# Ordering the reuse of the weight-splitting scratch: `split_wr` waits on ScalarE and VectorE in a two-stage attention and mixture-of-experts block

A Trainium2 kernel in raw Bass, reviewed for correctness before it was run.

## The reference

~~~python
import numpy as np
import jax
import jax.numpy as jnp
def _softmax(x, axis=-1):
    return jax.nn.softmax(x, axis=axis)
def _gelu(x):
    return jax.nn.gelu(x, approximate=True)
def _silu(x):
    return jax.nn.silu(x)
def _sigmoid(x):
    return jax.nn.sigmoid(x)
def _layernorm(x, axis=-1, eps=1e-05):
    m = jnp.mean(x, axis=axis, keepdims=True)
    v = jnp.var(x, axis=axis, keepdims=True)
    return (x - m) / jnp.sqrt(v + eps)
def _scatter_add(tgt, idx, src, axis=0):
    return tgt.at[idx].add(src)
def _segment_sum(src, seg, n):
    return jax.ops.segment_sum(src, seg, n)
kernel_name = 'mk_adaln_d1_jaxref_r8_327db2'
def setup_inputs(seed: int=0):
    np.random.seed(seed)
    _w = jnp.asarray
    def _L0_attn_setup():
        import jax, jax.numpy as jnp
        import numpy as np
        N_HEADS = 16
        PALACE_PERIOD = 8
        def _palace_mask(T, inter_palace_weight):
            idx = jnp.arange(T) % PALACE_PERIOD
            intra = idx[:, None] == idx[None, :]
            w = jax.nn.sigmoid(inter_palace_weight)
            return jnp.where(intra, jnp.float32(1.0), w)
        key = jax.random.key(seed)
        B, T, D = (2, 256, 128)
        x = jax.random.normal(key, (B, T, D), dtype=jnp.float32)
        inter_palace_weight = jnp.array(0.1, dtype=jnp.float32)
        return {'x': x, 'inter_palace_weight': inter_palace_weight}
    _L0_attn_in = _L0_attn_setup()
    def _L0_ffn_setup():
        import jax, jax.numpy as jnp
        import numpy as np
        B, L, D = (2, 256, 128)
        E = 15
        H = D * 1
        K = 3
        T = 1.0
        key = jax.random.key(seed)
        ks = jax.random.split(key, 12)
        s = 0.02
        return {'x': jax.random.normal(ks[0], (B, L, D), dtype=jnp.float32), 'router_W': jax.random.normal(ks[1], (D, E), dtype=jnp.float32) * s, 'router_b': jnp.zeros((E,), dtype=jnp.float32), 'sW1': jax.random.normal(ks[2], (D, H), dtype=jnp.float32) * s, 'sb1': jnp.zeros((H,), dtype=jnp.float32), 'sW2': jax.random.normal(ks[3], (H, D), dtype=jnp.float32) * s, 'sb2': jnp.zeros((D,), dtype=jnp.float32), 'eW1': jax.random.normal(ks[4], (E, D, H), dtype=jnp.float32) * s, 'eb1': jnp.zeros((E, H), dtype=jnp.float32), 'eW2': jax.random.normal(ks[5], (E, H, D), dtype=jnp.float32) * s, 'eb2': jnp.zeros((E, D), dtype=jnp.float32)}
    _L0_ffn_in = _L0_ffn_setup()
    _L0_c = _w((lambda *s: np.random.randn(*s).astype(np.float32) * 0.05)(2, 128))
    _L0_wmod = _w((lambda *s: np.random.randn(*s).astype(np.float32) * 0.05)(128, 6 * 128) * 128 ** (-0.5))
    _d = {'L0_attn_x': _L0_attn_in['x'], 'L0_attn_inter_palace_weight': _L0_attn_in['inter_palace_weight'], 'L0_ffn_router_W': _L0_ffn_in['router_W'], 'L0_ffn_router_b': _L0_ffn_in['router_b'], 'L0_ffn_sW1': _L0_ffn_in['sW1'], 'L0_ffn_sb1': _L0_ffn_in['sb1'], 'L0_ffn_sW2': _L0_ffn_in['sW2'], 'L0_ffn_sb2': _L0_ffn_in['sb2'], 'L0_ffn_eW1': _L0_ffn_in['eW1'], 'L0_ffn_eb1': _L0_ffn_in['eb1'], 'L0_ffn_eW2': _L0_ffn_in['eW2'], 'L0_ffn_eb2': _L0_ffn_in['eb2'], 'L0_c': _L0_c, 'L0_wmod': _L0_wmod}
    _x0 = _d['L0_attn_x']
    _d['L0_attn_x'] = jax.random.normal(jax.random.fold_in(jax.random.key(seed), 1), (2, 1024, 128), dtype=_x0.dtype)
    del _x0
    return _d
def reference(L0_attn_x, L0_attn_inter_palace_weight, L0_ffn_router_W, L0_ffn_router_b, L0_ffn_sW1, L0_ffn_sb1, L0_ffn_sW2, L0_ffn_sb2, L0_ffn_eW1, L0_ffn_eb1, L0_ffn_eW2, L0_ffn_eb2, L0_c, L0_wmod):
    def _L0_attn_ref(x, inter_palace_weight):
        import jax, jax.numpy as jnp
        import numpy as np
        N_HEADS = 16
        PALACE_PERIOD = 8
        def _palace_mask(T, inter_palace_weight):
            idx = jnp.arange(T) % PALACE_PERIOD
            intra = idx[:, None] == idx[None, :]
            w = jax.nn.sigmoid(inter_palace_weight)
            return jnp.where(intra, jnp.float32(1.0), w)
        B, T, D = x.shape
        H = N_HEADS
        hd = D // H
        scale = hd ** (-0.5)
        q = x.reshape(B, T, H, hd).transpose(0, 2, 1, 3)
        scores = jnp.einsum('bhqd,bhkd->bhqk', q, q) * scale
        m = _palace_mask(T, inter_palace_weight)
        attn = jax.nn.softmax(scores * m, axis=-1)
        out = jnp.einsum('bhqk,bhkd->bhqd', attn, q)
        return out.transpose(0, 2, 1, 3).reshape(B, T, D)
    def _L0_ffn_ref(x, router_W, router_b, sW1, sb1, sW2, sb2, eW1, eb1, eW2, eb2):
        import jax, jax.numpy as jnp
        import numpy as np
        B, L, D = (2, 256, 128)
        E = 15
        H = D * 1
        K = 3
        T = 1.0
        b, l, d = x.shape
        n = b * l
        xt = x.reshape(n, d)
        shared = jax.nn.relu(xt @ sW1 + sb1) @ sW2 + sb2
        logits = xt @ router_W + router_b
        probs = jax.nn.softmax(logits / T, axis=-1)
        top_p, top_i = jax.lax.top_k(probs, K)
        cw = jnp.zeros((n, E), dtype=probs.dtype)
        cw = cw.at[jnp.arange(n)[:, None], top_i].set(top_p)
        h = jax.nn.relu(jnp.einsum('nd,edh->neh', xt, eW1) + eb1)
        ye = jnp.einsum('neh,ehd->ned', h, eW2) + eb2
        routed = jnp.einsum('ned,ne->nd', ye, cw)
        return (shared + routed).reshape(b, l, d)
    x = L0_attn_x
    mod = (_silu(L0_c) @ L0_wmod).reshape(L0_c.shape[0], 6, 1, -1)
    sa, ca, ga, sb, cb, gb = (mod[:, 0], mod[:, 1], mod[:, 2], mod[:, 3], mod[:, 4], mod[:, 5])
    ga = (2 * (ga >= 0) - 1) * jnp.maximum(jnp.abs(ga), 0.25)
    gb = (2 * (gb >= 0) - 1) * jnp.maximum(jnp.abs(gb), 0.25)
    h = _layernorm(x, axis=-1) * (1 + ca) + sa
    x = x + ga * _L0_attn_ref(h, L0_attn_inter_palace_weight)
    h = _layernorm(x, axis=-1) * (1 + cb) + sb
    x = x + gb * _L0_ffn_ref(h, L0_ffn_router_W, L0_ffn_router_b, L0_ffn_sW1, L0_ffn_sb1, L0_ffn_sW2, L0_ffn_sb2, L0_ffn_eW1, L0_ffn_eb1, L0_ffn_eW2, L0_ffn_eb2)
    return x
_drawn_inputs = setup_inputs
def setup_inputs(seed=0):
    import zlib
    import numpy as np
    out = dict(_drawn_inputs(seed))
    spreads = {'L0_ffn_router_b': (0.0, 0.8),
     'L0_ffn_sb1': (0.0, 0.8),
     'L0_ffn_sb2': (0.0, 0.287),
     'L0_ffn_eb1': (0.0, 0.8),
     'L0_ffn_eb2': (0.0, 0.8)}
    factors = {'L0_ffn_router_W': 8.0,
     'L0_ffn_sW1': 7.359,
     'L0_ffn_sW2': 5.814,
     'L0_ffn_eW1': 8.0,
     'L0_ffn_eW2': 8.0}
    for name, (base, spread) in spreads.items():
        noise = np.random.default_rng([zlib.crc32(name.encode()), seed]).standard_normal(out[name].shape)
        drawn = base * np.exp(spread * noise) if base else spread * noise
        out[name] = jnp.asarray(drawn.astype(out[name].dtype))
    for name, factor in factors.items():
        out[name] = (out[name] * factor).astype(out[name].dtype)
    return out
~~~

## The kernel before

This version failed with a data race:

~~~text
RaceCondition: Single-core race (core 0)
WRITE(part) without proper synchronization with prior op READ(part) that updates split_wr to 16, but this WRITE only waited on split_wr >= 0. The prior op is SDMA packets on SWDGE queue 0 (qPoolDynamic) engines 0,1,2,3,4,5,6,7,8,9,10,11,12,13,14,15 (#12 on engine 0).
Prior Instruction I-547 :  PL DMACopy wait:S[split_ok]>=2 out=[dt.float32@w1_d_set:[[256, 128], [32768, 16], [1, 128]]] in=[dt.float32@part_set+2048:[[6144, 128], [128, 16], [1, 128]]] queue=qPoolDynamic mode=Copy oob_is_err=True cce_op=AluOpType.bypass single_packet=False ant_dge_precooked=False  update:S[split_wr]+=16
Current Instruction I-1294 : ACT Activation wait:S[filled]>=249 out=[dt.float32@part_set+3072:[[6144, 15], [1, 1024]]] in=[dt.float32@slot0_set:[[1024, 15], [1, 1024]], 0, 1, 0] func=ActivationFunctionType.Copy  update:S[cwT_ok]++1
~~~

Parts that the change does not touch are left out, as marked.

~~~python
from contextlib import ExitStack
import concourse.bass as bass
from concourse import mybir
F32 = mybir.dt.float32
F32R = mybir.dt.float32r
BF16 = mybir.dt.bfloat16
I32 = mybir.dt.int32
U32 = mybir.dt.uint32
ALU = mybir.AluOpType
ACT = mybir.ActivationFunctionType
AX = mybir.AxisListType
RMAX = bass.bass_isa.ReduceOp.max
B, T, D = 2, 1024, 128
H, HD = 16, 8
C = 8
M = T // C
E, K = 15, 3
NT = B * T
TILES = B * C
HG = B * H
G = 4
EPS = 1e-5
SCALE = HD ** -0.5
SAFE_EXPONENT = 60.0
ROUNDING = 1.001
PARTS = 3
ROWS = PARTS * PARTS * HD
KROWS = ROWS + PARTS
NG = HG // G
KEY_LOADS, QUERY_LOADS, SHIFT_LOADS = PARTS, 1, 2
STEPS = 2 * C
ITERS = HG // G // 2
SEC = G * C + 1
BODY = 2 * SEC
OUT_AT = 6
H2T_AT, LOGIT_AT, CWT_AT = 12, 20, SEC + 18
SLOTS = 3
CH = 512
HALVES = T // CH
FCH = T // CH
FALL = FCH * (E + 1)
UPB = 3
WARM_UP = 10
RING = 6
def adaln_block(nc, x, ipw, router_w, router_b, sw1, sb1, sw2, sb2, ew1, eb1, ew2, eb2, cvec, wmod, out,
                force_exact=True):
    ctx = ExitStack()
    with ctx:
        def sb(name, shape, dt=F32):
            return ctx.enter_context(nc.sbuf_tensor(name, shape, dt))
        def ps(name, shape):
            return ctx.enter_context(nc.psum_tensor(name, shape, F32))
        def sem(name):
            return ctx.enter_context(nc.semaphore(name))
# ... lines 55 to 115 left out
        with ExitStack() as operands:
            def operand(name, shape):
                return operands.enter_context(nc.sbuf_tensor(name, shape, BF16))
# ... lines 119 to 132 left out
        key_d = nc.dram_tensor("key_d", (NG, PARTS, HD, G, T), BF16, kind="Internal").ap()
        qry_d = nc.dram_tensor("qry_d", (NG, PARTS, HD, G, 2, T), BF16, kind="Internal").ap()
        shift_d = nc.dram_tensor("shift_d", (PARTS, HG, T), BF16, kind="Internal").ap()
        w2_d = nc.dram_tensor("w2_d", (E + 1, D, 2, D), F32, kind="Internal").ap()
        w1_d = nc.dram_tensor("w1_d", (E + 1, D, 2, D), F32, kind="Internal").ap()
        cw_d = nc.dram_tensor("cw_d", (B, E, T), F32, kind="Internal").ap()
# ... lines 139 to 191 left out
        split_ok = sem("split_ok")
        split_wr = sem("split_wr")
        ld_ws1 = sem("ld_ws1")
        ld_ws2 = sem("ld_ws2")
# ... lines 196 to 225 left out
        FIRST, MIDDLE, LAST = uses(first=True), uses(), uses(last=True)
# ... lines 227 to 243 left out
        OPND_LOADS = KEY_LOADS + QUERY_LOADS + SHIFT_LOADS
        PART_WRITES = 2 * PARTS
# ... lines 246 to 279 left out
        def _(sp):
# ... lines 281 to 361 left out
            with sp.Fori(1, ITERS) as it:
                for j in range(2):
                    sp.wait_ge(filled, BODY * it + SEC * (j + 1) - 1 - BODY)
                    load_group(it, j)
            sp.wait_ge(split_wr, 16 * 5)
            sp.dma_start(ws1[:], w1_d[E]).then_inc(ld_ws1, 16)
            for k in range(3):
# ... lines 369 to 405 left out
        def _(pool):
# ... lines 407 to 412 left out
            nc.gpsimd.iota(iota[:], [[1, E]], base=0, channel_multiplier=0,
                           allow_small_or_imprecise_dtypes=True).then_inc(consts, 1)
            for j in range(2):
                nc.gpsimd.memset(val[j][:], 0.0).then_inc(pool_seq, 1)
            pool.wait_ge(pool_seq, 3)
            for j in range(2):
                last = nc.gpsimd.memset(val[j][:, :, :, HD:HD + 1], 1.0)
            last.then_inc(consts, 1)
            for j in range(2):
                last = nc.gpsimd.memset(keys[j][:], 1.0)
            last.then_inc(consts, 1)
            def copy_values(it, j):
                at = 2 * G * HD * it + G * HD * j
                nc.gpsimd.tensor_copy(val[j][:, :, :, 0:HD],
                                      h_sb[:, :, bass.ds(at, G * HD)].rearrange("m c (d q) -> m c q d", q=G)
                                      ).then_inc(val_ok[j], 1)
            def modulate(b):
                pool.wait_ge(hT_mm, HALVES * (b + 1))
                h_b = h_sb[:, :, cols(b)]
                if b == 0:
                    third_part(0)
                nc.gpsimd.tensor_tensor(h_b, h_b, over_classes(mod[:, 1, cols(b)]), ALU.mult).then_inc(hmod_ok, 1)
                if b == 0:
                    third_part(1)
                pool.wait_ge(hmod_ok, 2 * b + 1)
                nc.gpsimd.tensor_tensor(h_b, h_b, over_classes(mod[:, 0, cols(b)]), ALU.add).then_inc(hmod_ok, 1)
            def third_part(half):
                at = slice(half * CH, (half + 1) * CH)
                pool.wait_ge(cut_a, 2 * half + 2)
                nc.gpsimd.tensor_tensor(part[:, 0, 2, 1, at], rem[:, 1, at], part[:, 0, 1, 1, at],
                                        ALU.subtract).then_inc(cut_p[0], 1)
            pool.wait_ge(ca1_ok, 1)
            modulate(0)
            pool.wait_ge(consts, 5)
            pool.wait_ge(hmod_ok, 2)
            for j in range(2):
                copy_values(0, j)
            pool.wait_ge(rest_go, 1)
            for p in range(PARTS):
                write_part(pool, 0, p, 1, NG // B, part_wr[0])
            modulate(1)
            for p in range(PARTS):
                write_part(pool, 1, p, 0, NG // B, part_wr[1])
            pool.wait_ge(hmod_ok, 4)
            pool.wait_ge(split_ok, 2)
            for s, w in enumerate((w1_hi, w1_raw)):
                pool.dma_start(w1_d[:, :, s].rearrange("e d h -> d e h"), w.rearrange("d (e h) -> d e h", h=D)
                             ).then_inc(split_wr, 16)
            pool.wait_ge(split_ok, 2 + HALVES + 1)
            pool.dma_start(w2_d[:, :, 1].rearrange("e d h -> d e h"), w2_raw.rearrange("d (e h) -> d e h", h=D)
                         ).then_inc(split_wr, 16)
            for half, w in enumerate(w2_hi):
                e = (E + 1) // 2 * half
                pool.dma_start(w2_d[e:e + (E + 1) // 2, :, 0].rearrange("e d h -> d e h"),
                             w[:].bitcast(F32).rearrange("d (e h) -> d e h", h=D)).then_inc(split_wr, 16)
            with pool.Fori(1, ITERS) as it:
                for j in range(2):
                    pool.wait_ge(pv_done, pv_count(it, -C if j == 0 else 0, HALVES - 1))
                    copy_values(it, j)
            for q in range(FCH):
                at = place(0, -1) + q
                pool.wait_ge(hid_ok, UPB + q + 1)
                nc.gpsimd.tensor_tensor(gat[:, at], hid[:, at], ones[:, 0:1].broadcast_to((128, CH)),
                                        ALU.mult).then_inc(gat_ok, 1)
            def weight(i, k):
                pool.wait_ge(row_ld[k], 16 * (i + 1))
                for q in range(FCH):
                    n, at = chunk(0, 3 * i + k + 1, q), place(0, k) + q
                    pool.wait_ge(hid_ok, UPB + n + 1)
                    pool.wait_ge(l2_done, n + 1)
                    nc.gpsimd.tensor_tensor(gat[:, at], hid[:, at], cwb[k][:, q * CH:(q + 1) * CH],
                                            ALU.mult).then_inc(gat_ok, 1)
            experts(pool, 0, 0, E // 3, weight)
            def low_part(m, at):
                pool.wait_ge(ghi_ok, FCH * m + 1)
                nc.gpsimd.tensor_tensor(gat_lo[:, at], gat[:, at], gat_hi[:, at].bitcast(F32),
                                        ALU.subtract).then_inc(glo_ok[0], 1)
            low_part(0, place(1, -1))
            experts(pool, 1, 0, E // 3, lambda i, k: low_part(3 * i + k + 1, place(1, k)))
        @block.scalar
        def _(act):
            act.sem_inc(hid_ok, UPB)
            act.wait_ge(ld_c, 32)
            nc.scalar.activation(sil[:, 0], cT[:], ACT.Exp, scale=-1.0).then_inc(act_exp, 1)
            nc.scalar.activation(wcol[:, 1:2], wcol[:, 0:1], ACT.Exp, scale=-1.0).then_inc(act_exp, 1)
            act.wait_ge(ld_wm, 16)
            nc.scalar.activation(grouped(wmp[:]), in_groups(wm[:, 0:2 * D]), ACT.Copy).then_inc(wmp_ok, 1)
            act.wait_ge(consts, 2)
            act.wait_ge(silu_ok, 1)
            for b in range(B):
                nc.scalar.activation(silb[:, b], ones[:], ACT.Copy, scale=sil[:, 3, b:b + 1]).then_inc(silb_ok, 1)
            act.wait_ge(mod_mm, 1)
            nc.scalar.activation(modT[:].rearrange("p k b -> p (k b)"), slot[2][:, CH:CH + 3 * B],
                                 ACT.Copy).then_inc(mod_ok, 1)
            nc.scalar.activation(mod[:, 0:2], acc[:, 0:CH], ACT.Copy).then_inc(mod_ok, 1)
            act.wait_ge(mod_mm, 2)
            nc.scalar.activation(mod[:, 2:4], acc[:, CH:T], ACT.Copy).then_inc(mod_ok, 1)
            nc.scalar.activation(mod[:, 4], slot[2][:, 0:B * D], ACT.Copy).then_inc(mod_ok, 1)
            act.wait_ge(aff_ok, 1)
            for b in range(B):
                for half in range(HALVES):
                    act.wait_ge(hT_mm, HALVES * b + half + 1)
                    at = slice(half * CH, (half + 1) * CH)
                    nc.scalar.activation(hT[:, b * T + half * CH:b * T + (half + 1) * CH], z_slot[b][:, at],
                                         ACT.Identity, bias=modT[:, 0, b:b + 1], scale=aff[:, 0, b:b + 1]
                                         ).then_inc(hT_ok, 1)
                    if b == 0:
                        nc.scalar.activation(hw[:, at], z_slot[b][:, at], ACT.Identity, bias=aff[:, 2, b:b + 1],
                                             scale=aff[:, 1, b:b + 1]).then_inc(hw_ok, 1)
                        act.wait_ge(hw_ok, half + 1)
                        nc.scalar.activation(part[:, b, 0, 1, at], hw[:, at], ACT.Copy).then_inc(cut_a, 1)
                        act.wait_ge(rem_ok, half + 1)
                        nc.scalar.activation(part[:, b, 1, 1, at], rem[:, 1, at], ACT.Copy).then_inc(cut_a, 1)
                if b == 0:
                    act.wait_ge(reach_ok, 1)
                    nc.scalar.activation(spart[:], spart1[:].unsqueeze(2).broadcast_to((128, PARTS, B * 128)),
                                         ACT.Copy).then_inc(spart_ok, 1)
                    act.wait_ge(spart_ok, 1)
                    write_shift(act)
            def h2_to_sbuf(b, src):
                nc.scalar.activation(hT[:, b * T:(b + 1) * T], src[:], ACT.Copy).then_inc(h2T_ok, 1)
            def exp_logits(b):
                act.wait_ge(lsub, b + 1)
                nc.scalar.activation(lg[:, b, 1], lg[:, b, 0], ACT.Exp).then_inc(lexp, 1)
            def weights_to_sbuf(b, src):
                nc.scalar.activation(cwT[:, b], src[0:E, :], ACT.Copy).then_inc(cwT_ok, 1)
            def exps(it, body):
                for r, (kind, j, c, q) in enumerate(body):
                    if kind in ("none", "turn", "logit"):
                        continue
                    act.wait_ge(filled, fill_count(it, r, body))
                    if kind == "h2T":
                        h2_to_sbuf(0, slot[r % SLOTS])
                    elif kind == "cwT":
                        weights_to_sbuf(0, slot[r % SLOTS])
                    else:
                        step = C * j + c
                        if q == 0 and not (body is FIRST and step < 2):
                            act.wait_ge(pv_done, pv_count(it, step - 1, HALVES - 1))
                        nc.scalar.activation(prob[c % 2][:, q, :], slot[r % SLOTS][:], ACT.Exp,
                                             scale=SCALE).then_inc(exp_done, 1)
                    if body is LAST and r == LOGIT_AT + 4:
                        exp_logits(0)
            exps(0, FIRST)
            with act.Fori(1, ITERS - 1) as it:
                exps(it, MIDDLE)
            exps(ITERS - 1, LAST)
            def hidden(b, m, at, bias):
                for q in range(FCH):
                    n = chunk(b, m, q)
                    act.wait_ge(l1_done, n + 1)
                    act.wait_ge(gat_ok, n + 1)
                    nc.scalar.activation(hid[:, at + q], up_bank[(at + q) % UPB], ACT.Relu,
                                         bias=bias).then_inc(hid_ok, 1)
            def gated(b):
                for q in range(FCH):
                    act.wait_ge(l2_done, RING + chunk(b, E, q) + 1)
                    nc.scalar.activation(hT[:, b * T + q * CH:b * T + (q + 1) * CH], sums[b][:, q * CH:(q + 1) * CH],
                                         ACT.Identity, bias=gbT[:, 3, b:b + 1], scale=gbT[:, 2, b:b + 1]
                                         ).then_inc(ffT_ok, 1)
            def to_f32r(b, i, k):
                act.wait_ge(w1_ld[k], 32 * (E // 3 * b + i + 1))
                nc.scalar.activation(w1r[k][:], w1[k][:], ACT.Copy).then_inc(w1_ok, 1)
            def routed(b, i, k):
                hidden(b, 3 * i + k + 1, place(b, k), b1[k][:])
                if b:
                    second_to_f32r(i, k)
                to_f32r(b, i + (k + 2) // 3, (k + 2) % 3)
            def second_to_f32r(i, k):
                act.wait_ge(w2_ld[k], 16 * (E // 3 + i + 1))
                nc.scalar.activation(w2r[k][:], w2s[k][:], ACT.Copy).then_inc(w2_ok, 1)
            act.wait_ge(ld_ws1, 16)
            nc.scalar.activation(ws1r[:], ws1[:], ACT.Copy).then_inc(ws1_ok, 1)
            to_f32r(0, 0, 0)
            to_f32r(0, 0, 1)
            hidden(0, 0, place(0, -1), bs1[:])
            def routed0(i, k):
                routed(0, i, k)
            experts(act, 0, 0, 2, routed0)
            routed0(2, 0)
            act.wait_ge(h2T_mm, 1)
            h2_to_sbuf(1, slot[2])
            routed0(2, 1)
            routed0(2, 2)
            routed0(3, 0)
            exp_logits(1)
            routed0(3, 1)
            routed0(3, 2)
            routed0(4, 0)
            act.wait_ge(cwT_mm, 1)
            weights_to_sbuf(1, slot[2])
            routed0(4, 1)
            routed0(4, 2)
            act.wait_ge(ld_ws2, 16)
            nc.scalar.activation(ws2r[:], ws2s[:], ACT.Copy).then_inc(w2_ok, 1)
            hidden(1, 0, place(1, -1), bs1[:])
            routed(1, 0, 0)
            gated(0)
            routed(1, 0, 1)
            routed(1, 0, 2)
            experts(act, 1, 1, E // 3 - 1, lambda i, k: routed(1, i, k))
            routed(1, E // 3 - 1, 0)
            for k in range(1, 3):
                hidden(1, E - 2 + k, place(1, k), b1[k][:])
                second_to_f32r(E // 3 - 1, k)
            gated(1)
        @block.vector
        def _(dve):
            seq = [0]
            v = nc.vector
            def link(ins):
                seq[0] += 1
                ins.then_inc(dve_seq, 1)
                dve.wait_ge(dve_seq, seq[0])
            dve.wait_ge(act_exp, 2)
            link(v.tensor_scalar(sil[:, 1], sil[:, 0], 1.0, None, ALU.add))
            link(v.reciprocal(sil[:, 2], sil[:, 1]))
            v.tensor_tensor(sil[:, 3], sil[:, 2], cT[:], ALU.mult).then_inc(silu_ok, 1)
            def moments(src, b, lo=0, hi=C):
                for c in range(lo, hi):
                    last = v.bn_stats(stats[:, b, c], src[:, c, cols(b)])
                return last
            def statistics(b):
                for c in range(C):
                    last = v.bn_aggr(mv[:, b, c], stats[:, b, c])
                link(last)
                var, y, t = rstd[:, b, 0], rstd[:, b, 1], rstd[:, b, 2]
                link(v.tensor_scalar(var, mv[:, b, :, 1], EPS, None, ALU.add))
                link(v.tensor_scalar(rint[:, b, 0], var.bitcast(I32), 1, None, ALU.logical_shift_right))
                link(v.tensor_scalar(rint[:, b, 1], rint[:, b, 0], -1.0, float(0x5F3759DF), ALU.mult, ALU.add))
                for guess in (rint[:, b, 1].bitcast(F32), y, y):
                    link(v.tensor_tensor(t, guess, guess, ALU.mult))
                    link(v.scalar_tensor_tensor(t, t, -0.5, var, ALU.mult, ALU.mult))
                    link(v.scalar_tensor_tensor(y, t, 1.5, guess, ALU.add, ALU.mult))
            def normalised(src, b, reorder=False, lo=0, hi=C):
                for c in range(lo, hi):
                    z_c, x_c = h_sb[:, c, cols(b)], src[:, c, cols(b)]
                    if reorder:
                        z_c, x_c = grouped(z_c), in_groups(x_c)
                    last = v.tensor_scalar(z_c, x_c, mv[:, b, c, 0:1],
                                           rstd[:, b, 1, c:c + 1], ALU.subtract, ALU.mult)
                return last
            def modulated(b, add_row, mul_row):
                h_b = h_sb[:, :, cols(b)]
                link(v.tensor_tensor(h_b, h_b, over_classes(mod[:, mul_row, cols(b)]), ALU.mult))
                return v.tensor_tensor(h_b, h_b, over_classes(mod[:, add_row, cols(b)]), ALU.add)
            def gate(dst, tmp):
                link(v.tensor_scalar(tmp, dst, -1.0, 0.25, ALU.mult, ALU.max))
                link(v.tensor_tensor(tmp, tmp, dst, ALU.max))
                link(v.tensor_scalar(dst, dst, 0.0, 2.0, ALU.is_ge, ALU.mult))
                link(v.scalar_tensor_tensor(dst, dst, -1.0, tmp, ALU.add, ALU.mult))
            def cut(b):
                for half in range(HALVES):
                    at = slice(half * CH, (half + 1) * CH)
                    src = hT[:, b * T + half * CH:b * T + (half + 1) * CH]
                    n = HALVES * b + half
                    dve.wait_ge(hT_ok, n + 1)
                    v.tensor_copy(part[:, b, 0, 0, at], src).then_inc(cut_v, 1)
                    if b:
                        link(v.tensor_scalar(hw[:, at], src, wcol[:, 2:3], None, ALU.mult))
                        link(v.tensor_copy(part[:, b, 0, 1, at], hw[:, at]))
                        dve.wait_ge(cut_p[0], half + 1)
                    elif half == 0:
                        link(moments(x_sb, 1, C // 2, C))
                    if b == 0:
                        dve.wait_ge(cut_a, 2 * n + 1)
                    v.tensor_tensor(rem[:, 1, at], hw[:, at], part[:, b, 0, 1, at], ALU.subtract).then_inc(rem_ok, 1)
                    dve.wait_ge(cut_v, 3 * n + 1)
                    link(v.tensor_tensor(rem[:, 0, at], src, part[:, b, 0, 0, at], ALU.subtract))
                    v.tensor_copy(part[:, b, 1, 0, at], rem[:, 0, at]).then_inc(cut_v, 1)
                    if b:
                        dve.wait_ge(rem_ok, n + 1)
                        link(v.tensor_copy(part[:, b, 1, 1, at], rem[:, 1, at]))
                    dve.wait_ge(cut_v, 3 * n + 2)
                    v.tensor_tensor(part[:, b, 2, 0, at], rem[:, 0, at], part[:, b, 1, 0, at],
                                    ALU.subtract).then_inc(cut_v, 1)
                    if b:
                        v.tensor_tensor(part[:, b, 2, 1, at], rem[:, 1, at], part[:, b, 1, 1, at],
                                        ALU.subtract).then_inc(cut_p[1], 1)
            dve.wait_ge(ld_x[0], 16)
            link(moments(x_sb, 0))
            statistics(0)
            link(v.tensor_scalar(wcol[:, 1:2], wcol[:, 1:2], 1.0, None, ALU.add))
            dve.wait_ge(mod_ok, 1)
            link(v.tensor_scalar(aff[:, 0], modT[:, 1], 1.0, None, ALU.add))
            link(v.reciprocal(wcol[:, 2:3], wcol[:, 1:2]))
            v.tensor_scalar(aff[:, 1], aff[:, 0], wcol[:, 2:3], None, ALU.mult)
            v.tensor_scalar(aff[:, 2], modT[:, 0], wcol[:, 2:3], None, ALU.mult).then_inc(aff_ok, 1)
            normalised(x_sb, 0, True, 0, C // 2).then_inc(z_ok, 1)
            normalised(x_sb, 0, True, C // 2, C).then_inc(z_ok, 1)
            dve.wait_ge(mod_ok, 2)
            v.tensor_scalar(mod[:, 1], mod[:, 1], 1.0, None, ALU.add).then_inc(ca1_ok, 1)
            dve.wait_ge(ld_x[1], 16)
            moments(x_sb, 1, 0, C // 2)
            cut(0)
            v.tensor_reduce(reach[:, 1:2], mod[:, 0], AX.X, ALU.max, apply_absolute_value=True)
            link(v.tensor_reduce(reach[:, 0:1], mod[:, 1], AX.X, ALU.max, apply_absolute_value=True))
            link(v.tensor_scalar(reach[:, 2:3], reach[:, 1:2], float(HD) ** 0.5, None, ALU.mult))
            link(v.scalar_tensor_tensor(reach[:, 3:4], reach[:, 0:1], float(D) ** 0.5, reach[:, 2:3], ALU.mult, ALU.add))
            link(v.scalar_tensor_tensor(reach[:, 4:5], reach[:, 3:4], -ROUNDING, reach[:, 3:4], ALU.mult, ALU.mult))
            limit = 1.0 if force_exact else -SAFE_EXPONENT / SCALE
            v.tensor_scalar(flag[:], reach[:, 4:5], limit, None, ALU.is_lt).then_inc(flag_ok, 1)
            link(v.tensor_copy(spart1[:, 0:1], reach[:, 4:5]))
            link(v.tensor_tensor(reach[:, 5:6], reach[:, 4:5], spart1[:, 0:1], ALU.subtract))
            link(v.tensor_copy(spart1[:, 1:2], reach[:, 5:6]))
            v.tensor_tensor(spart1[:, 2:3], reach[:, 5:6], spart1[:, 1:2], ALU.subtract).then_inc(reach_ok, 1)
            statistics(1)
            normalised(x_sb, 1, True, 0, C // 2).then_inc(z_ok, 1)
            normalised(x_sb, 1, True, C // 2, C).then_inc(z_ok, 1)
            cut(1)
            exact = exact_wanted(dve)
            with dve.If(exact > 0):
                dve.sem_inc(ex_max, C)
                with dve.Fori(0, NG) as n:
                    for u in range(G * C):
                        dve.wait_ge(ex_mm, G * C * n + u + 1)
                        v.reduce_max(shift[:].rearrange("p g c -> p (g c)")[:, bass.ds(G * C * n + u, 1)],
                                     slot[u % 2][:], AX.X, negate=True).then_inc(ex_max, 1)
                dve.wait_ge(shiftT_mm, 1)
                dve.wait_ge(shift_wr, 16)
                sT = acc[:, 0:B * 128]
                v.tensor_copy(spart[:, 0], sT).then_inc(ex_seq, 1)
                dve.wait_ge(ex_seq, 1)
                v.tensor_tensor(srem[:], sT, spart[:, 0], ALU.subtract).then_inc(ex_seq, 1)
                dve.wait_ge(ex_seq, 2)
                v.tensor_copy(spart[:, 1], srem[:]).then_inc(ex_seq, 1)
                dve.wait_ge(ex_seq, 3)
                v.tensor_tensor(spart[:, 2], srem[:], spart[:, 1], ALU.subtract).then_inc(spart_ok, 1)
            dve.wait_ge(mod_ok, 4)
            v.tensor_copy(gbT[:, 0], modT[:, 2])
            link(v.tensor_scalar(mod[:, 4], mod[:, 4], 1.0, None, ALU.add))
            gate(mod[:, 2], modt[:])
            gate(gbT[:, 0], gbT[:, 1])
            dve.wait_ge(ld_ffn, 96)
            link(v.tensor_copy(gbT[:, 2], gbT[:, 0]))
            link(v.tensor_scalar(gbT[:, 3], gbT[:, 0], b2c[:, 0:1], None, ALU.mult))
            def split_weights():
                dve.wait_ge(raw_ld, 64)
                v.tensor_copy(w1_hi.bitcast(F32R), w1_raw).then_inc(split_ok, 1)
                dve.wait_ge(split_ok, 1)
                v.tensor_tensor(w1_raw.bitcast(F32R), w1_raw, w1_hi, ALU.subtract).then_inc(split_ok, 1)
                for half, hi in enumerate(w2_hi):
                    v.tensor_copy(hi[:], w2_raw[:, half * T:(half + 1) * T]).then_inc(split_ok, 1)
                dve.wait_ge(split_ok, 2 + HALVES)
                for half, hi in enumerate(w2_hi):
                    raw = w2_raw[:, half * T:(half + 1) * T]
                    last = v.tensor_tensor(raw.bitcast(F32R), raw, hi[:].bitcast(F32), ALU.subtract)
                last.then_inc(split_ok, 1)
            def split_rows(b):
                src = hT[:, b * T:(b + 1) * T]
                dve.wait_ge(h2T_ok, b + 1)
                link(v.tensor_copy(hT_hi[b][:], src))
                v.tensor_tensor(hT_lo[b][:], src, hT_hi[b][:].bitcast(F32), ALU.subtract).then_inc(h2s_ok, 1)
            def take_sums(it, j):
                for half in range(HALVES):
                    dve.wait_ge(pv_done, pv_count(it, C * j, half))
                    v.tensor_copy(oT[:, half * CH:(half + 1) * CH],
                                  acc[:, half * CH:(half + 1) * CH]).then_inc(evac, 1)
            def divide(it, j, count, src):
                dve.wait_ge(filled, count)
                sums = src[:].rearrange("m (c q k) -> m c q k", c=C, q=G)
                link(v.reciprocal(rden[:], sums[:, :, :, HD]))
                at = G * HD * (2 * it + j - 1)
                v.tensor_tensor(attn[:, :, at:at + G * HD].rearrange("m c (q d) -> m c q d", q=G),
                                sums[:, :, :, 0:HD], rden[:].unsqueeze(3).broadcast_to((128, C, G, HD)),
                                ALU.mult).then_inc(norm_done, 1)
            def residual(b):
                a = attn[:, :, cols(b)]
                link(v.tensor_tensor(a, a, over_classes(mod[:, 2, cols(b)]), ALU.mult))
                link(v.tensor_tensor(a, a, x_sb[:, :, cols(b)], ALU.add))
            def route(b, src):
                def over_tiles(row):
                    return row.unsqueeze(1).broadcast_to((128, C, E))
                def over_experts(col):
                    return col.unsqueeze(2).broadcast_to((128, C, E))
                l0, l1, l2, l3 = (lg[:, b, k] for k in range(4))
                link(v.tensor_tensor(l0, src[:, 0:16 * C].rearrange("p (t e) -> p t e", e=16)[:, :, 0:E],
                                     over_tiles(rb[:]), ALU.add))
                link(v.reduce_max(lred[:, b, 0], l0, AX.X))
                v.tensor_tensor(l0, l0, over_experts(lred[:, b, 0]), ALU.subtract).then_inc(lsub, 1)
                dve.wait_ge(lexp, b + 1)
                link(v.tensor_reduce(lred[:, b, 1], l1, AX.X, ALU.add))
                link(v.reciprocal(lred[:, b, 2], lred[:, b, 1]))
                link(v.tensor_tensor(l0, l1, over_experts(lred[:, b, 2]), ALU.mult))
                for c in range(C):
                    last = v.max(top[:, b, c], l0[:, c])
                link(last)
                for c in range(C):
                    last = v.max_index(topi[:, b, c], top[:, b, c], l0[:, c])
                link(last)
                link(v.tensor_copy(topf[:, b], topi[:, b]))
                link(v.tensor_tensor(l1, over_tiles(iota[:]), over_experts(topf[:, b, :, 0]), ALU.is_equal))
                for k in range(1, K):
                    link(v.tensor_tensor(l2, over_tiles(iota[:]), over_experts(topf[:, b, :, k]), ALU.is_equal))
                    link(v.tensor_tensor(l1, l1, l2, ALU.add))
                v.tensor_tensor(l3, l0, l1, ALU.mult).then_inc(cw_ok, 1)
            for it in range(ITERS):
                body = FIRST if it == 0 else LAST if it == ITERS - 1 else MIDDLE
                for j in range(2):
                    if it + j == 0:
                        continue
                    take_sums(it, j)
                    r = body.index(("turn", j, 0, 0))
                    divide(it, j, fill_count(it, r, body), slot[r % SLOTS])
                    if (it, j) == (0, 1):
                        split_weights()
                    if (it, j) == (ITERS // 2, 0):
                        dve.wait_ge(norm_done, norm_count(it, j))
                        residual(0)
                        link(moments(attn, 0))
                        statistics(0)
                        link(normalised(attn, 0))
                        modulated(0, 3, 4).then_inc(h_ok, 1)
                    if (it, j) == (ITERS - 1, 0):
                        r = body.index(("logit", 0, 0, 0))
                        dve.wait_ge(filled, fill_count(it, r, body))
                        route(0, slot[r % SLOTS])
                        split_rows(0)
            take_sums(ITERS, 0)
            divide(ITERS, 0, fill_count(ITERS - 1, len(LAST), LAST) + 1, slot[2])
            dve.wait_ge(norm_done, norm_count(ITERS, 0))
            residual(1)
            link(moments(attn, 1))
            statistics(1)
            link(normalised(attn, 1))
            modulated(1, 3, 4).then_inc(h_ok, 1)
            dve.wait_ge(logit_mm, 1)
            route(1, slot[2])
            split_rows(1)
            def weight(m, at, row):
                for q in range(FCH):
                    n, g = chunk(1, m, q), gat[:, at + q]
                    dve.wait_ge(hid_ok, UPB + n + 1)
                    dve.wait_ge(l2_done, n + 1)
                    if row is None:
                        if q == 0:
                            dve.wait_ge(gat_ok, RING + FALL)
                            dve.wait_ge(filled, BODY * ITERS + 3)
                        ins = v.tensor_copy(g, hid[:, at + q])
                    else:
                        ins = v.tensor_tensor(g, hid[:, at + q], row[:, q * CH:(q + 1) * CH], ALU.mult)
                    ins.then_inc(gat_ok, 1)
                    dve.wait_ge(gat_ok, RING + n + 1)
                    v.tensor_copy(gat_hi[:, at + q], g).then_inc(ghi_ok, 1)
                dve.wait_ge(ghi_ok, FCH * m + FCH)
                v.tensor_tensor(gat_lo[:, at + 1], gat[:, at + 1], gat_hi[:, at + 1].bitcast(F32),
                                ALU.subtract).then_inc(glo_ok[1], 1)
            def routed(i, k):
                dve.wait_ge(row_ld[k], 16 * (E // 3 + i + 1))
                weight(3 * i + k + 1, place(1, k), cwb[k])
            def output(b):
                for half in range(HALVES):
                    lo, hi = half * C // HALVES, (half + 1) * C // HALVES
                    dve.wait_ge(y_mm, HALVES * b + half + 1)
                    v.tensor_tensor(h_sb[:, lo:hi, cols(b)], attn[:, lo:hi, cols(b)],
                                    y_sums[b][:].rearrange("m (c d) -> m c d", c=C)[:, lo:hi], ALU.add).then_inc(y_ok, 1)
            weight(0, place(1, -1), None)
            experts(dve, 1, 0, 2, routed)
            output(0)
            experts(dve, 1, 2, E // 3, routed)
            output(1)
        @block.tensor
        def _(pe):
            mm = nc.tensor.matmul
            def turn(dst, src, lo=0, hi=C):
                for c in range(lo, hi):
                    last = nc.tensor.transpose(dst[:, c * M:(c + 1) * M], src(c), ident[:])
                return last
            pe.sem_inc(l2_done, RING)
            pe.wait_ge(wmp_ok, 1)
            pe.wait_ge(silu_ok, 1)
            for k, w_k in enumerate((wmp[:, 0:D], wmp[:, D:2 * D], wm[:, 5 * D:6 * D])):
                mm(slot[2][:, CH + k * B:CH + (k + 1) * B], w_k, sil[:, 3], start=True, stop=True)
            def spread_modulation(dst, w, n):
                for b in range(B):
                    last = mm(dst.rearrange("p (k b d) -> p k b d", k=n, b=B)[:, :, b], silb[:, b], w,
                              start=True, stop=True)
# ... lines 890 to 1086 left out
_INS = ["L0_attn_x", "L0_attn_inter_palace_weight", "L0_ffn_router_W", "L0_ffn_router_b", "L0_ffn_sW1",
        "L0_ffn_sb1", "L0_ffn_sW2", "L0_ffn_sb2", "L0_ffn_eW1", "L0_ffn_eb1", "L0_ffn_eW2", "L0_ffn_eb2",
        "L0_c", "L0_wmod"]
def kernel(**inputs):
# ... lines 1091 to 1095 left out
    for name in _INS:
# ... lines 1097 to 1100 left out
        args.append(nc.dram_tensor(f"in_{name}", a.shape, mybir.dt.from_np(a.dtype), kind="ExternalInput").ap())
    out = nc.dram_tensor("out", (B, T, D), F32, kind="ExternalOutput").ap()
# ... lines 1103 to 1106 left out
~~~

## The change

The kernel splits the expert weights into a high and a low part in SBUF scratch, some of which shares memory with `part`. The Pool queue then writes those parts to `w1_d` and `w2_d` in DRAM. Later the same scratch holds the transposed combine weights `cwT`, and the row splits `hT_hi` and `hT_lo` are written too. The change makes ScalarE, before each `cwT` write, and VectorE, before each row split, wait until all five write-out DMAs have completed.

~~~diff
--- before.py
+++ after.py
@@ -534,8 +534,9 @@
             def exp_logits(b):
                 act.wait_ge(lsub, b + 1)
                 nc.scalar.activation(lg[:, b, 1], lg[:, b, 0], ACT.Exp).then_inc(lexp, 1)
             def weights_to_sbuf(b, src):
+                act.wait_ge(split_wr, 16 * 5)
                 nc.scalar.activation(cwT[:, b], src[0:E, :], ACT.Copy).then_inc(cwT_ok, 1)
             def exps(it, body):
                 for r, (kind, j, c, q) in enumerate(body):
                     if kind in ("none", "turn", "logit"):
@@ -760,8 +761,9 @@
                 last.then_inc(split_ok, 1)
             def split_rows(b):
                 src = hT[:, b * T:(b + 1) * T]
                 dve.wait_ge(h2T_ok, b + 1)
+                dve.wait_ge(split_wr, 16 * 5)
                 link(v.tensor_copy(hT_hi[b][:], src))
                 v.tensor_tensor(hT_lo[b][:], src, hT_hi[b][:].bitcast(F32), ALU.subtract).then_inc(h2s_ok, 1)
             def take_sums(it, j):
                 for half in range(HALVES):
~~~

## The check

The check is the build for the chip, then a run in the instruction-level simulator with its race detector on. The run must end, and the outputs must be finite and agree with the reference within bounds. The ways it can end:

A. it passes
B. a data race: two accesses to the same memory (SBUF, PSUM or DRAM) that nothing orders, a PSUM bank conflict among them
C. a semaphore race: a wait that different increments can meet, or an increment or clear that is not ordered with a wait and can change what the wait sees
D. deadlock or hang: instructions wait on each other for ever, whether the build finds the cycle, the simulator stops, or the run times out
E. NaN or inf turns up in an output or on the way
F. wrong values: finite, but they differ from the reference by more than the check allows
G. a read of memory that was never written or still holds another tile's data, or an access out of bounds
H. the build refuses the kernel: no space, an operand or instruction that the hardware rules do not allow, or a check of the builder such as low-precision accumulation
I. the chip stops the program with an error

## The review, before the run

**The reported race.** `part` has 6144 fp32 per partition. The DMA that raced reads 16 x 128 fp32 at `part_set+2048`, which is 2048 to 4095; it is the `w1_hi` write-out. `cwT[:, 0]` starts at 3072 and takes 1024 fp32, so it covers the upper half of `w1_hi`. By the same layout `cwT[:, 1]` covers 4096 to 5119, which may hold another split operand. ScalarE previously reached the b=0 write through `filled`, which does not carry the completion of Pool's DMAs.

**Counts on `split_wr`.** Pool issues two DMAs for `w1_hi` and `w1_raw`, one for `w2_raw` and two for `w2_hi`. That is 5 x 16 = 80, all outside any loop. `act.wait_ge(split_wr, 16 * 5)` asks for the full total. Completions of different DMAs can interleave, but no partial set reaches 80. SP already used the same threshold. No clear or further increment is shown.

**Coverage of `cwT`.** The wait sits inside `weights_to_sbuf`, so it guards both b=0 in `LAST` and the later b=1 call. A DMA's completion also implies that the VectorE splits before it are finished, because Pool waits for `split_ok` before issuing.

**Coverage of the row splits.** `split_rows` now waits before the first write to `hT_hi[b]`. The `hT_lo[b]` write follows in the same stream. If `w2_hi` shares memory with these tensors, both batches are ordered.

**Deadlock.** `split_weights` runs at (it, j) = (0, 1) and raises `split_ok` by 1 + 1 + 2 + 1 = 5. Pool's largest wait is `2 + HALVES + 1` = 5. All five DMAs are issued before Pool's `Fori(1, ITERS)`. With ITERS = 4, the new waits come at iteration 3 or later. The DMAs need nothing from the late ScalarE or VectorE work, so there is no cycle.

**Other writers of the scratch.** `gat` and `hid` may also lie on split scratch, and Pool never waits on `split_wr` before writing `gat`. There is a chain, however. SP waits for 80 and loads `ws1`. ScalarE waits for `ld_ws1` and writes `ws1r`. PE is expected to wait on that before `l1_done`. `hidden` waits for `l1_done` and raises `hid_ok`, on which Pool and VectorE wait. In ScalarE's stream, the b=0 `cwT` wait also comes before every `hidden`. These writes are therefore ordered transitively.

**DRAM.** The visible load from the split arrays, `sp.dma_start(ws1[:], w1_d[E])`, follows SP's wait for 80. ScalarE, VectorE and Pool issue no loads from `w1_d` or `w2_d`; the remaining loads belong to elided SP code.

**Earlier uses of `part`.** The part writes for batch 1 must finish before the raw weights land there. VectorE's split waits for `raw_ld` at 64, and the previous run executed that split without a report. `cwT` comes long after it.

**Shapes and numerics.** The change alters no operand, dtype or access pattern. The `w1_d` views are 128 x 16 x 128, and each half of `w2_hi` holds 8 x 128 = 1024 columns; both match. Any value error would have to predate the change. The previous run stopped before the feed-forward phase finished, so it gives no proof of the final values.

**Least trusted place.** The feed-forward overlays and the elided PE and SP code deserve the least trust. The previous run stopped at the first `cwT` write, so a second unordered reuse later on would not have been reported. From the visible code, every scratch writer after the split either waits directly or inherits the wait, and no specific leftover pair was found.

Chances: A 0.69, B 0.15, C 0.03, D 0.03, E 0.01, F 0.05, G 0.02, H 0.01, I 0.01.

Forecast: A.

## The result

The version passed the check.

## Why

The change adds one line on each of two engines, and the two versions differ in nothing else; the line on ScalarE closes the reported race.

**The reported pair.** The first write-out, `w1_hi` to `w1_d`, reads `part_set+2048` over 16 x 128 elements, which is 2048 to 4095. The ScalarE copy writes `part_set+3072` over 1024 elements, which is 3072 to 4095, so it lands on the upper half of that source. Before the change that write waited for `filled`, and the tool found it had "only waited on split_wr >= 0". Now `act.wait_ge(split_wr, 16 * 5)` stands directly before the copy in `weights_to_sbuf`. A wait on `split_ok` in that place would not have served: it counts the VectorE splits, and the DMA still reads after them.

**The threshold.** Pool issues two, one and two DMAs on `split_wr`, each adding 16, all outside its loop: 80 in total. The wait asks for exactly 80. The Trainium skill's page "DMA: Bandwidth & Descriptors" says the SDMA engines of one transfer finish separately and that transfers sharing a semaphore can fill each other's counts, so only the full total proves that all have landed. A wait for 64 could have passed with one transfer partly open. A wait for 96 could never have been met by the increments shown.

**No cycle.** VectorE runs `split_weights` at (it, j) = (0, 1) and brings `split_ok` to 1 + 1 + 2 + 1 = 5. Pool's largest wait on it, `2 + HALVES + 1`, is 5, and its five DMAs come before `pool.Fori(1, ITERS)`. ITERS is 32 / 4 / 2 = 4, so the new waits are first reached in the trip with index 3. In `LAST`, `exp_logits(0)` follows position 24 (`LOGIT_AT + 4`), while `CWT_AT` is 33 + 18 = 51. ScalarE therefore serves VectorE's `route(0)` before it reaches its own new wait. None of the five DMAs needs work behind either wait.

**Second calls.** No shown line lowers `split_wr`, and each engine runs in order. The wait for b = 0 therefore also covers b = 1, and the later waits are already met.

**Later writers.** Pool's first write of `gat` waits for `hid_ok` at `UPB + q + 1`. ScalarE gives the first `UPB` at its start, and every further increment shown is in `hidden`, which comes after the `cwT` wait in its stream. Pool and VectorE thus inherit the full count through `hid_ok`. SP keeps its own `sp.wait_ge(split_wr, 16 * 5)` before loading `ws1`.

**What is not settled.** The earlier run was reported at the `cwT` write, so it does not show whether `split_rows` also raced. The widths fit a shared home: each half of `w2_hi` is 8 x 128 = 1024 columns, as wide as `hT_hi[b]`. The declarations are left out, however. A version with only the ScalarE wait is not run, so the need for the VectorE wait is open. That the rest is sound rests on the pass, since much of the PE and SP code is left out.

## On a chip

The router takes its top three after a ScalarE `Exp`, and the Trainium skill's page "ScalarE: Activation LUTs" gives an error of up to 187 ULP for that function, computed from its tables over [-10, 10], so two nearly equal experts could be ranked otherwise on a chip than in the reference. A chip run of this kernel is not run; the ordering argument itself rests on the code.

## The review in hindsight

The forecast was right. Two steps decided it: 5 x 16 = 80 increments set against `16 * 5`, and the check that all five DMAs are issued before Pool's loop and need nothing behind the new waits. Together they close the reported pair and, as far as the shown code goes, rule out a hang at the new waits.

One link was weaker than it had to be. For `gat` and `hid` the review first leaned on PE, which "is expected to wait on that before `l1_done`", and that line is left out. The argument it added next is enough alone: ScalarE passes its wait for 80 before any `hidden`, so every `hid_ok` above `UPB` carries the full count.

The place of `cwT[:, 1]`, given as 4096 to 5119, is an inference from the layout. Nothing hangs on it, because the earlier wait in the same stream covers both batches.

## What to carry to other kernels

When scratch is reused after DMAs have read it, make the engine that writes next wait for the DMAs' own completion count; a semaphore for the compute that filled the scratch does not order the read. If several DMAs that can be in flight together share that semaphore, wait for the sum of all their increments, and check that they are all issued ahead of anything the new wait can block. A race report names one pair, so list the other writers of the same memory and trace each back to that count, directly or through a semaphore raised after it.
